# A change to a kernel

A Trainium2 kernel in Tile. Each change is traced through the code before it is run; then its result is given, and at the end why.

## The inputs

The reference program's inputs, by name, type and shape:

~~~text
L0_attn_x: float32 [16, 256, 128]
L0_attn_gamma: float32 [1, 1, 128]
L0_attn_beta: float32 [1, 1, 128]
L0_attn_w_qkv: float32 [128, 384]
L0_attn_w_out: float32 [128, 128]
L0_attn_b_out: float32 [128]
L0_ffn_gate_w: float32 [8, 128]
L0_ffn_w1: float32 [8, 128, 128]
L0_ffn_w2: float32 [8, 128, 128]
L0_ffn_w3: float32 [8, 128, 128]
L0_ffn_sw1: float32 [128, 128]
L0_ffn_sw2: float32 [128, 128]
L0_ffn_sw3: float32 [128, 128]
L0_ffn_expert_bias: float32 [8]
L1_attn_Wq: float32 [128, 1024]
L1_attn_Wk: float32 [128, 1024]
L1_attn_Wv: float32 [128, 1024]
L1_attn_Wo: float32 [1024, 128]
L1_attn_Kq: float32 [16, 64, 64]
L1_attn_Kk: float32 [16, 64, 64]
L1_ffn_Wqkv: float32 [6, 128, 3072]
L1_ffn_q_scale: float32 [6, 64]
L1_ffn_k_scale: float32 [6, 64]
L1_ffn_Wo: float32 [6, 1024, 128]
L1_ffn_ln_g: float32 [6, 128]
L1_ffn_ln_b: float32 [6, 128]
L1_ffn_W1: float32 [6, 128, 682]
L1_ffn_b1: float32 [6, 682]
L1_ffn_W2: float32 [6, 341, 128]
L1_ffn_b2: float32 [6, 128]
~~~

## The kernel

This version passes the check below. Parts that the changes do not touch are left out, as marked.

~~~python
import heapq
from contextlib import ExitStack
from functools import partial
from itertools import zip_longest
import concourse.bass as bass
import concourse.tile as tile
from concourse import mybir
from concourse._compat import with_exitstack
F32 = mybir.dt.float32
I32 = mybir.dt.int32
AF = mybir.ActivationFunctionType
ALU = mybir.AluOpType
AX = mybir.AxisListType
PSUM = bass.MemoryType.PSUM
P = 128
NSEQ = 16
SEQ = 256
TPS = SEQ // P
SPU = 2
NU = NSEQ // SPU
TPU = SPU * TPS
UT = SPU * SEQ
DEPTH = 6
HEADS = 16
DH = 64
WIN = 32
QB = 64
KB = QB + WIN
XW = WIN + SEQ + 1
NB = P // WIN
AHEAD = 3
NEXP = 8
INNER = HEADS * DH
DI = 341
FCH = [(0, 128), (128, 128), (256, 85)]
EPS = 1e-5
FEPS = 1e-12
class Buf:
    def __init__(self, kind):
        self.kind, self.left, self.t, self.slot = kind, 0, None, None
class Step:
    def __init__(self, eng, work, fn, after, takes, uses, rank, table, count):
        self.eng, self.work, self.fn, self.rank = eng, work, fn, rank
        self.count = count
        self.takes, self.uses, self.table = takes, uses, table
        self.next, self.wait = [], 0
        for b in (*takes, *uses):
            b.left += 1
        for s in after:
            s.next.append(self)
            self.wait += 1
class Plan:
    LAG = {"pe": 0.25, "act": 0.15, "dve": 0.12, "pool": 0.15, "sp": 2.0}
    SWITCH = 1.3
    BLOCK, SPAN = 256, 3.6
    def __init__(self, slots):
        self.slots, self.steps, self.tick = slots, [], 0
        self.free = {k: list(range(len(v))) for k, v in slots.items()}
    def step(self, eng, work, fn, after=(), takes=(), uses=(), rank=0, table=None, count=0):
        after = [a for a in after if a is not None]
        s = Step(eng, work, fn, after, takes, uses, rank, table, count)
        self.steps.append(s)
        return s
# ... lines 64 to 69 left out
        half, pair = self.free["half"], self.free["pair"]
# ... lines 71 to 79 left out
    def _give(self, b):
        if b.kind != "bank":
            self.free[b.kind].append(b.slot)
            return
        p, h = b.slot
        half = self.free["half"]
        if (p, 1 - h) in half:
            half.remove((p, 1 - h))
            self.free["pair"].append(p)
        else:
            half.append(b.slot)
    def run(self):
        self.free["half"] = []
        at = {}
        ready = {}
        events = []
        count = 0
# ... lines 97 to 177 left out
    def _dense(self, s, now, past, events):
        room = self.BLOCK - s.count
        for t, c in reversed(past):
            room -= c
            if room < 0:
                wait = t + self.SPAN - s.work
                if wait > now + 1e-6:
                    self.unique -= 1
                    heapq.heappush(events, (wait, self.unique, None))
                    return True
                return False
        return False
    def _fits(self, kinds, k):
        want = kinds.count(k)
        if k == "bank":
            return want <= len(self.free["half"]) + 2 * len(self.free["pair"])
        return want <= len(self.free[k])
class Part:
    pass
def interleave(parts):
    for _ in zip_longest(*parts):
        pass
@with_exitstack
def tile_kernel(ctx: ExitStack, tc: tile.TileContext, a: dict, out: bass.AP):
    nc = tc.nc
    pe, act, dve, pool, sp = nc.tensor, nc.scalar, nc.vector, nc.gpsimd, nc.sync
    const = ctx.enter_context(tc.tile_pool(name="const", bufs=1))
    res = ctx.enter_context(tc.tile_pool(name="res", bufs=1))
    small = ctx.enter_context(tc.tile_pool(name="small", bufs=4))
    def load(pl, shape, src, name, **kw):
        t = pl.tile(shape, F32, name=name, tag=name, **kw)
        sp.dma_start(out=t, in_=src)
        return t
    def load_bc(pl, n, src, name, **kw):
        t = pl.tile([P, n], F32, name=name, tag=name, **kw)
        sp.dma_start(out=t, in_=src.partition_broadcast(P))
        return t
    ident = load(const, [P, P], a["c_ident"], "ident")
    nhalf = const.tile([P, 1], F32, name="nhalf")
    pool.memset(nhalf, -0.5)
    ones_mean = const.tile([P, P], F32, name="ones_mean")
    pool.memset(ones_mean, 1.0 / P)
    def bc(ap, shape, axis):
        return ap.unsqueeze(axis).to_broadcast(shape)
    def rsqrt(o, i, n):
        pool.tensor_tensor(o, i, nhalf.to_broadcast([P, n]), ALU.pow)
    def layernorm(dst, src, n):
        st = small.tile([P, n, 6], F32, name="ln_st", tag=f"ln_st{n}")
        mv = small.tile([P, n, 2], F32, name="ln_mv", tag=f"ln_mv{n}")
        ve = small.tile([P, n], F32, name="ln_ve", tag=f"ln_ve{n}")
        rs = small.tile([P, n], F32, name="ln_rs", tag=f"ln_rs{n}")
        for j in range(n):
            dve.bn_stats(st[:, j, :], src[:, j, :])
            dve.bn_aggr(mv[:, j, :], st[:, j, :])
        dve.tensor_scalar(ve, mv[:, :, 1], EPS, None, ALU.add)
        rsqrt(rs, ve, n)
        for j in range(n):
            dve.tensor_scalar(
                dst[:, j, :], src[:, j, :], mv[:, j, 0:1], rs[:, j : j + 1],
                ALU.subtract, ALU.mult,
            )
    def transpose4(ps, src, n):
        for j in range(n):
            pe.transpose(ps[:, j * P : (j + 1) * P], src[:, j, :], ident)
    def unit_dram(t, u):
        return t[u * SPU : (u + 1) * SPU].rearrange("s (t p) d -> p (s t) d", p=P)
    dr = ctx.enter_context(tc.tile_pool(name="dr", bufs=1, space=bass.MemoryType.DRAM))
    keep = [dr.tile([P, UT], F32, name=f"keep{u}", tag=f"keep{u}") for u in range(NU)]
    xs = [
        res.tile([P, SPU, XW], F32, name=f"xs{u}", tag=f"xs{u}") for u in range(NU)
    ]
    for u in range(NU):
        pool.memset(xs[u][:, :, 0 : WIN + 1], 0.0)
    wp = ctx.enter_context(tc.tile_pool(name="wp", bufs=1))
    def load_attn_weights(wp, i):
        w = {}
        w["qkv"] = load(wp, [P, 3 * INNER], a["L1_ffn_Wqkv"][i], "d_wqkv")
        w["o"] = load(
            wp, [P, 8, P], a["L1_ffn_Wo"][i].rearrange("(c p) d -> p c d", p=P), "d_wo"
        )
        w["sc"] = load_bc(wp, 4 * DH, a["qk_scale"][i], "d_sc")
        return w
    def load_ffn_weights(wp, i):
        w = {}
        w["1"] = load(wp, [P, 2 * DI], a["L1_ffn_W1"][i], "d_w1")
        w["2"] = wp.tile([P, 3, P], F32, name="d_w2")
        sp.dma_start(
            out=w["2"][:, 0:2, :],
            in_=a["L1_ffn_W2"][i, 0:256].rearrange("(c p) d -> p c d", p=P),
        )
        sp.dma_start(out=w["2"][:85, 2, :], in_=a["L1_ffn_W2"][i, 256:DI])
        w["b"] = load(wp, [P, 9], a["d_bias"][i], "d_bias")
        return w
    abc = ctx.enter_context(ExitStack())
    xres = abc.enter_context(tc.tile_pool(name="xres", bufs=1))
    xu = [xres.tile([P, TPU, P], F32, name=f"xu{u}", tag=f"xu{u}") for u in range(NU)]
    with ExitStack() as st:
        wa = st.enter_context(tc.tile_pool(name="wa", bufs=1))
        sa = st.enter_context(tc.tile_pool(name="sa", bufs=2))
        pa = st.enter_context(tc.tile_pool(name="pa", bufs=8, space=PSUM))
        def ps():
            return pa.tile([P, 512], F32, name="pa_t", tag="pa")
        xin = []
        def load_x(u):
            t = sa.tile([P, TPU, P], F32, name="xin", bufs=3)
            sp.dma_start(out=t, in_=unit_dram(a["L0_attn_x"], u))
            xin.append(t)
# ... lines 285 to 292 left out
        for u in range(NU):
# ... lines 294 to 296 left out
            xn = sa.tile([P, TPU, P], F32, name="a_xn")
# ... lines 298 to 300 left out
            xnT = sa.tile([P, UT], F32, name="a_xnT")
# ... lines 302 to 304 left out
            mk = small.tile([P, SPU], F32, name="a_mk")
# ... lines 306 to 308 left out
            ek = sa.tile([P, UT], F32, name="a_ek")
            sk = small.tile([P, SPU], F32, name="a_sk")
# ... lines 311 to 316 left out
            rk = small.tile([P, SPU], F32, name="a_rk")
# ... lines 318 to 320 left out
            qT = sa.tile([P, UT], F32, name="a_qT")
# ... lines 322 to 328 left out
            v4 = sa.tile([P, TPU, P], F32, name="a_v4")
# ... lines 330 to 332 left out
            ek4 = sa.tile([P, TPU, P], F32, name="a_ek4")
            act.copy(ek4.rearrange("p j d -> p (j d)"), pe_k)
            pc = ps()
            cx = sa.tile([P, SPU, P], F32, name="a_cx")
# ... lines 337 to 352 left out
            oT = sa.tile([P, UT], F32, name="a_oT")
# ... lines 354 to 360 left out
            y4 = sa.tile([P, TPU, P], F32, name="a_y4")
# ... lines 362 to 366 left out
    with ExitStack() as st:
        wb = st.enter_context(tc.tile_pool(name="wb", bufs=1))
        sb = st.enter_context(tc.tile_pool(name="sb", bufs=3))
        pb = st.enter_context(tc.tile_pool(name="pb", bufs=8, space=PSUM))
        NE1 = NEXP + 1
        def ps():
            return pb.tile([P, 512], F32, name="pb_t", tag="pb")
# ... lines 374 to 379 left out
        for u in range(NU):
# ... lines 381 to 383 left out
            xt = sb.tile([P, UT], F32, name="b_xT")
# ... lines 385 to 391 left out
            sc = sb.tile([P, TPU, NEXP], F32, name="b_sc")
# ... lines 393 to 395 left out
            bs = sb.tile([P, TPU, NEXP], F32, name="b_bs")
            dve.tensor_tensor(bs, sc, bc(eb, [P, TPU, NEXP], 1), ALU.add)
            sh = [P, TPU, NEXP, NEXP]
            gt = sb.tile(sh, F32, name="b_gt")
            eq = sb.tile(sh, F32, name="b_eq")
# ... lines 401 to 405 left out
            rank = sb.tile([P, TPU, NEXP], F32, name="b_rank")
            dve.tensor_reduce(rank, gt, AX.X, ALU.add)
            s1 = sb.tile([P, TPU, NE1], F32, name="b_s1")
# ... lines 409 to 412 left out
            s2 = sb.tile([P, TPU, NE1], F32, name="b_s2")
            dve.tensor_tensor(s2, s1, s1, ALU.mult)
            r4 = sb.tile([P, TPU, P], F32, name="b_r4")
            for j in range(TPU):
                py = ps()
                xj = xt[:, j * P : (j + 1) * P]
                for g in range(3):
# ... lines 420 to 427 left out
                    h = sb.tile([P, 3, P], F32, name="b_h")
# ... lines 429 to 442 left out
                    hT = sb.tile([P, 3 * P], F32, name="b_hT")
# ... lines 444 to 452 left out
    with ExitStack() as st:
        wc = st.enter_context(tc.tile_pool(name="wc", bufs=1))
        wf = {}
        for nm in ("q", "k"):
            wf[nm] = wc.tile([P, INNER], F32, name=f"c_wf{nm}", tag=f"c_wf{nm}")
        with ExitStack() as pre:
            sp_ = pre.enter_context(tc.tile_pool(name="c_pre", bufs=1))
            pp_ = pre.enter_context(tc.tile_pool(name="c_pps", bufs=2, space=PSUM))
            for nm in ("q", "k"):
                wT = load(sp_, [P, 8, P], a[f"c_w{nm}T"], f"c_w{nm}T")
                kb = sp_.tile([P, 8, P], F32, name=f"c_kb{nm}", tag=f"c_kb{nm}")
# ... lines 464 to 467 left out
                for hf in range(2):
                    pw = pp_.tile([P, 512], F32, name="c_pw")
# ... lines 470 to 475 left out
        wv = load(wc, [P, INNER], a["L1_attn_Wv"], "c_wv")
# ... lines 477 to 480 left out
        sc_ = st.enter_context(tc.tile_pool(name="sc", bufs=2))
        pf_ = st.enter_context(tc.tile_pool(name="pf", bufs=2, space=PSUM))
        pt_ = st.enter_context(tc.tile_pool(name="pt", bufs=2, space=PSUM))
        po_ = st.enter_context(tc.tile_pool(name="po", bufs=1, space=PSUM))
        def ps2():
            return pf_.tile([P, 1024], F32, name="pf_t", tag="pf")
        def ps1():
            return pt_.tile([P, 512], F32, name="pt_t", tag="pt")
        def features(q):
            q.va = sc_.tile([P, TPS, HEADS, DH + 1], F32, name="c_va")
# ... lines 491 to 493 left out
            for t in range(TPS):
# ... lines 495 to 500 left out
                for nm in ("q", "k"):
# ... lines 502 to 506 left out
                    mx = sc_.tile([P, HEADS], F32, name="c_mx")
                    mn = sc_.tile([P, HEADS], F32, name="c_mn")
                    dve.tensor_reduce(mx, f3, AX.X, ALU.max)
                    dve.tensor_reduce(mn, f3, AX.X, ALU.min)
                    e = sc_.tile([P, HEADS, 2, DH], F32, name="c_e")
# ... lines 512 to 515 left out
                    sm = sc_.tile([P, 2 * HEADS], F32, name="c_sm")
# ... lines 517 to 520 left out
                    for g in range(4):
                        if t == 0:
                            q.fT[nm, g] = sc_.tile(
# ... lines 524 to 536 left out
        def combine(q):
            y = sc_.tile([P, TPS, HEADS, DH], F32, name="c_y", bufs=1)
            for g in range(4):
                po = po_.tile([P, 2, 512], F32, name="c_po")
                for k in range(4):
# ... lines 542 to 549 left out
                    A = sc_.tile([P, 3 * P], F32, name="c_A", bufs=3)
# ... lines 551 to 565 left out
                z = sc_.tile([P, TPS, 4], F32, name="c_z")
# ... lines 567 to 573 left out
            for t in range(TPS):
                j = q.s * TPS + t
                yT = sc_.tile([P, 8, P], F32, name="c_yT")
# ... lines 577 to 604 left out
        before = None
        for u in range(NU):
            px = ps1()
            transpose4(px, xu[u], TPU)
            xt = sc_.tile([P, UT], F32, name="c_xT")
            act.copy(xt, px)
            r4 = sc_.tile([P, TPU, P], F32, name="c_r4")
            for s in range(SPU):
                q = Part()
                q.u, q.s, q.xt, q.r4 = u, s, xt, r4
                interleave([features(q)] if before is None else [combine(before), features(q)])
                before = q
        interleave([combine(before)])
    abc.close()
    with ExitStack() as st:
        wps = [wp, st.enter_context(tc.tile_pool(name="wp2", bufs=1))]
        wps = [wp, st.enter_context(tc.tile_pool(name="wp2", bufs=1))]
        cd = st.enter_context(tc.tile_pool(name="cd", bufs=1))
        sd = st.enter_context(tc.tile_pool(name="sd", bufs=4))
        pp = st.enter_context(tc.tile_pool(name="pp", bufs=1, space=PSUM))
        def several(pl, n, shape, name):
            return [pl.tile(shape, F32, name=f"{name}{k}", tag=f"{name}{k}") for k in range(n)]
        win = cd.tile([P, TPS, 2 * WIN], F32, name="d_win")
        for b in range(NB):
            r = slice(b * WIN, (b + 1) * WIN)
            o = (b % 2) * WIN
            sp.dma_start(out=win[r], in_=a["c_win"][r, :, o : o + 2 * WIN])
        rope = load(cd, [P, 2, TPS, 2 * DH], a["c_rope"], "d_rope")
        hs = [P, HEADS, DH]
        slots = {
            "pair": several(pp, 4, [P, 1024], "pp"),
            "kT": several(cd, 2, [P, 8, WIN + SEQ], "d_kT"),
            "qT": several(cd, 3, [P, 8, P], "d_qT"),
            "va": several(cd, 2, [P, NB, 8, DH + 1], "d_va"),
            "sq": several(cd, 2, hs, "d_sq"),
            "t1": several(cd, 4, hs, "d_t1"),
            "t2": several(cd, 2, hs, "d_t2"),
            "e": several(cd, 2, [P, 8, 2, 2 * WIN], "d_e"),
            "eT": several(cd, 2, [P, 8, P], "d_eT"),
            "y": several(cd, 2, [P, 8, 2, DH], "d_y"),
            "oT": several(cd, 2, [P, 8, SEQ], "d_oT"),
            "xc": several(cd, 1, [P, TPU, P], "f_xc"),
            "xn": several(cd, 1, [P, UT], "f_xn"),
            "h": several(cd, 4, [P, UT], "f_h"),
        }
        for kT in slots["kT"]:
            pool.memset(kT[:, :, 0:WIN], 0.0)
        for va in slots["va"]:
            pool.memset(va[:, :, :, DH : DH + 1], 1.0)
        plan = Plan(slots)
        step = plan.step
        def heads(ap):
            return ap.rearrange("p (h d) -> p h d", d=DH)
        def swapped(ap):
            return ap.rearrange("p (h x d) -> p h x d", x=2, d=DH // 2)[:, :, ::-1, :]
        def projections(q, t):
            rank = q.rank + t
            xj = q.x[:, WIN + t * P : WIN + (t + 1) * P]
            o = Part()
            t1s, adds, reds = [], [], []
            def product(qk, pj):
                for hf in range(2):
                    c = qk * INNER + hf * 512
                    pe.matmul(
                        pj.t[:, hf * 512 : (hf + 1) * 512], lhsT=xj,
                        rhs=q.w["qkv"][:, c : c + 512], start=True, stop=True,
                    )
            def first(qk, pj, t1):
                cc = slice(qk * DH, (qk + 1) * DH)
                dve.tensor_tensor(
                    t1.t, heads(pj.t), bc(q.lay.tab[:, 0, t, cc], hs, 1), ALU.mult
                )
            def second(qk, pj, t2):
                cc = slice(qk * DH, (qk + 1) * DH)
                h4 = [P, HEADS, 2, DH // 2]
                dve.tensor_tensor(
                    t2.t.rearrange("p h (x d) -> p h x d", x=2), swapped(pj.t),
                    bc(q.lay.tab[:, 1, t, cc].rearrange("p (x d) -> p x d", x=2), h4, 1),
                    ALU.mult,
                )
            def squares(qk, sq):
                if qk == 0:
                    o.ss = sd.tile([P, 2, HEADS], F32, name="d_ss")
                dve.tensor_reduce(o.ss[:, qk, :], sq.t, AX.X, ALU.add)
            def floor():
                o.ss = o.ss.rearrange("p g h -> p (g h)")
                dve.tensor_scalar(o.ss, o.ss, 1e-24, None, ALU.max)
            def guess():
                o.rn = sd.tile([P, 2 * HEADS], F32, name="d_rn")
                act.activation(o.rn, o.ss, AF.Ln)
                act.activation(o.rn, o.rn, AF.Exp, scale=-0.5)
            def refine():
                r = sd.tile([P, 2 * HEADS], F32, name="d_rt")
                dve.tensor_tensor(r, o.rn, o.rn, ALU.mult)
                dve.scalar_tensor_tensor(r, r, -0.5, o.ss, ALU.mult, ALU.mult)
                dve.scalar_tensor_tensor(o.rn, r, 1.5, o.rn, ALU.add, ALU.mult)
            def scale(qk, t1):
                pool.tensor_tensor(
                    t1.t, t1.t, bc(o.rn[:, qk * HEADS : (qk + 1) * HEADS], hs, 2), ALU.mult
                )
            def turn(t1, pz):
                for c in range(8):
                    pe.transpose(
                        pz.t[:, c * P : (c + 1) * P],
                        t1.t[:, 2 * c : 2 * c + 2, :].rearrange("p h d -> p (h d)"), ident,
                    )
            def put(dst, off, pz):
                act.copy(
                    dst.t[:, :, off : off + P], pz.t.rearrange("p (c n) -> p c n", n=P)
                )
            for qk in range(2):
                pj, sq, t1, t2 = Buf("pair"), Buf("sq"), Buf("t1"), Buf("t2")
                mm = step(
                    "pe", 1.76, partial(product, qk, pj), [*q.ready, *q.loaded, q.gate(t)],
                    [pj], rank=rank, count=8,
                )
                s = step(
                    "act", 0.97,
                    lambda sq=sq, pj=pj: act.activation(sq.t, heads(pj.t), AF.Square),
                    [mm], [sq], [pj], rank,
                )
                a1 = step("dve", 1.14, partial(first, qk, pj, t1), [mm, q.tabbed], [t1], [pj], rank)
                a2 = step("dve", 1.14, partial(second, qk, pj, t2), [mm, q.tabbed], [t2], [pj], rank)
                reds.append(step("dve", 1.14, partial(squares, qk, sq), [s, *reds], [], [sq], rank))
                adds.append(
                    step(
                        "pool", 2.35,
                        lambda t1=t1, t2=t2: pool.tensor_tensor(t1.t, t1.t, t2.t, ALU.add),
                        [a1, a2], [], [t1, t2], rank,
                    )
                )
                t1s.append(t1)
            fl = step("dve", 0.22, floor, reds, rank=rank)
            gu = step("act", 0.45, guess, [fl], rank=rank, table=("exp", 0))
            nm = step("dve", 0.68, refine, [gu], rank=rank)
            if t == 0:
                q.kT = Buf("kT")
            qT = Buf("qT")
            o.done = []
            for qk in range(2):
                dst, off = (q.kT, WIN + t * P) if qk else (qT, 0)
                pz = Buf("pair")
                m = step("pool", 1.9, partial(scale, qk, t1s[qk]), [nm, adds[qk]], [], [t1s[qk]], rank)
                tn = step("pe", 0.88, partial(turn, t1s[qk], pz), [m], [pz], [t1s[qk]], rank, count=16)
                new = [dst] if (qk == 0 or t == 0) else []
                o.done.append(
                    step(
                        "act", 0.97, partial(put, dst, off, pz), [tn], new,
                        [pz] + ([] if new else [dst]), rank,
                    )
                )
            q.turned.append(o.done[1])
            o.qT = qT
            q.tiles.append(o)
        def attention(q, t):
            rank = q.rank + t
            o = q.tiles[t]
            qT, kT = o.qT, q.kT
            pS, e, va, eT, y = Buf("pair"), Buf("e"), Buf("va"), Buf("eT"), Buf("y")
            def scores(g):
                for c in (2 * g, 2 * g + 1):
                    for par in range(2):
                        r = slice(par * DH, (par + 1) * DH)
                        s0 = par * 512 + c * 2 * WIN
                        for b in range(NB):
                            k0 = t * P + b * WIN
                            pe.matmul(
                                pS.t[b * WIN : (b + 1) * WIN, s0 : s0 + 2 * WIN],
                                lhsT=qT.t[r, c, b * WIN : (b + 1) * WIN],
                                rhs=kT.t[r, c, k0 : k0 + 2 * WIN],
                                start=True, stop=True,
                            )
            def mask():
                dve.tensor_tensor(
                    e.t.rearrange("p c a k -> p a c k"),
                    pS.t.rearrange("p (a c k) -> p a c k", a=2, k=2 * WIN),
                    win[:, t, :].unsqueeze(1).unsqueeze(1).to_broadcast([P, 2, 8, 2 * WIN]),
                    ALU.add,
                )
            def top():
                o.m = sd.tile([P, HEADS], F32, name="d_m")
                dve.tensor_reduce(
                    o.m, e.t.rearrange("p c a k -> p (c a) k"), AX.X, ALU.max
                )
            def below():
                e3 = e.t.rearrange("p c a k -> p (c a) k")
                pool.tensor_tensor(e3, e3, bc(o.m, [P, HEADS, 2 * WIN], 2), ALU.subtract)
            def exps():
                ef = e.t.rearrange("p c a k -> p (c a k)")
                act.activation(ef, ef, AF.Exp)
            def values(b2, pv):
                wv = q.w["qkv"][:, 2 * INNER :].rearrange("p (c a d) -> p a c d", a=2, d=DH)
                for j in range(2):
                    x0 = t * P + (2 * b2 + j) * WIN
                    for par in range(2):
                        pe.matmul(
                            pv.t[par * DH : (par + 1) * DH, j * 512 : (j + 1) * 512],
                            lhsT=q.x[:, x0 : x0 + 2 * WIN], rhs=wv[:, par, :, :],
                            start=True, stop=True,
                        )
            def put_values(b2, pv):
                act.copy(
                    va.t[:, 2 * b2 : 2 * b2 + 2, :, 0:DH],
                    pv.t.rearrange("p (j c d) -> p j c d", j=2, d=DH),
                )
            def turn(src, pz):
                for c in range(8):
                    pe.transpose(
                        pz.t[:, c * P : (c + 1) * P],
                        src.t[:, c, :, :].rearrange("p a k -> p (a k)"), ident,
                    )
            def mix(hh, g, po):
                for k in (2 * g, 2 * g + 1):
                    c = 4 * hh + k
                    for par in range(2):
                        r = slice(par * DH, (par + 1) * DH)
                        s0 = par * 512 + k * (DH + 1)
                        for b in range(NB):
                            pe.matmul(
                                po.t[b * WIN : (b + 1) * WIN, s0 : s0 + DH + 1],
                                lhsT=eT.t[r, c, b * WIN : (b + 1) * WIN],
                                rhs=va.t[r, b, c, :], start=True, stop=True,
                            )
            def divide(hh, po):
                o4 = po.t.rearrange("p (a n) -> p a n", a=2)[:, :, : 4 * (DH + 1)].rearrange(
                    "p a (k d) -> p a k d", d=DH + 1
                )
                z = sd.tile([P, 2, 4], F32, name="d_z")
                dve.reciprocal(z, o4[:, :, :, DH])
                dve.tensor_tensor(
                    y.t[:, 4 * hh : 4 * hh + 4, :, :].rearrange("p k a d -> p a k d"),
                    o4[:, :, :, 0:DH], bc(z, [P, 2, 4, DH], 3), ALU.mult,
                )
            def put_out(pz):
                act.copy(
                    q.oT.t[:, :, t * P : (t + 1) * P],
                    pz.t.rearrange("p (c n) -> p c n", n=P),
                )
            sc = []
            for g in range(4):
                sc.append(
                    step(
                        "pe", 0.48, partial(scores, g), [o.done[0], *q.turned[: t + 1], *sc[-1:]],
                        [] if g else [pS], [qT, kT] + ([pS] if g else []), rank, count=64,
                    )
                )
            mk = step("dve", 1.15, mask, sc, [e], [pS], rank)
            tp = step("dve", 1.14, top, [mk], [], [e], rank)
            be = step("pool", 1.95, below, [tp], [], [e], rank)
            ex = step("act", 0.98, exps, [be], [], [e], rank, ("exp", 0))
            q.soft.append(be)
            vs = []
            for b2 in range(NB // 2):
                pv = Buf("pair")
                v = step(
                    "pe", 1.94, partial(values, b2, pv), [*q.ready, *q.loaded, sc[-1]], [pv], [], rank, count=16,
                )
                vs.append(
                    step(
                        "act", 0.97, partial(put_values, b2, pv), [v],
                        [] if b2 else [va], [pv] + ([va] if b2 else []), rank,
                    )
                )
            pz = Buf("pair")
            te = step("pe", 0.88, partial(turn, e, pz), [ex], [pz], [e], rank, count=16)
            pe_ = step(
                "act", 0.97,
                lambda: act.copy(eT.t.rearrange("p c n -> p (c n)"), pz.t), [te], [eT], [pz], rank,
            )
            ds = []
            for hh in range(2):
                po = Buf("pair")
                mx = []
                for g in range(2):
                    mx.append(
                        step(
                            "pe", 0.38, partial(mix, hh, g, po), [pe_, *vs, *mx], [] if g else [po],
                            [eT, va] + ([po] if g else []), rank, count=64,
                        )
                    )
                ds.append(
                    step(
                        "dve", 0.85, partial(divide, hh, po), mx,
                        [] if hh else [y], [po] + ([y] if hh else []), rank,
                    )
                )
            py = Buf("pair")
            ty = step("pe", 0.88, partial(turn, y, py), ds, [py], [y], rank, count=16)
            if t == 0:
                q.oT = Buf("oT")
            q.outs.append(
                step(
                    "act", 0.97, partial(put_out, py), [ty],
                    [] if t else [q.oT], [py] + ([q.oT] if t else []), rank,
                )
            )
        def output(q):
            pr = Buf("bank")
            def product():
                for c in range(8):
                    pe.matmul(
                        pr.t[:, :SEQ], lhsT=q.w["o"][:, c, :], rhs=q.oT.t[:, c, :],
                        start=(c == 0), stop=(c == 7),
                    )
            def add():
                for h2 in range(2):
                    hp = slice(h2 * DH, (h2 + 1) * DH)
                    xo = q.x[hp, WIN + h2 : WIN + h2 + SEQ]
                    dve.tensor_tensor(xo, pr.t[hp, :SEQ], xo, ALU.add)
            rank = q.rank + 1
            mm = step("pe", 3.5, product, [*q.outs, *q.loaded], [pr], [q.oT], rank, count=32)
            return step("dve", 0.9, add, [mm], [], [pr], rank)
        def feed_forward(u, w, after, loaded, rank):
            x = xs[u]
            px, pn, po = Buf("bank"), Buf("bank"), Buf("bank")
            xc, xn = Buf("xc"), Buf("xn")
            gates, firsts, hs_ = [], [], []
            o = Part()
            def turn():
                for s in range(SPU):
                    for t in range(TPS):
                        j = s * TPS + t
                        pe.transpose(
                            px.t[:, j * P : (j + 1) * P],
                            x[:, s, WIN + t * P : WIN + (t + 1) * P], ident,
                        )
            def stats():
                o.mv = sd.tile([P, TPU, 2], F32, name="f_mv")
                stt = sd.tile([P, TPU, 6], F32, name="f_st")
                o.ve = sd.tile([P, TPU], F32, name="f_ve")
                for j in range(TPU):
                    dve.bn_stats(stt[:, j, :], px.t[:, j * P : (j + 1) * P])
                for j in range(TPU):
                    dve.bn_aggr(o.mv[:, j, :], stt[:, j, :])
                dve.tensor_scalar(o.ve, o.mv[:, :, 1], EPS, None, ALU.add)
            def root():
                o.rs = sd.tile([P, TPU], F32, name="f_rs")
                rsqrt(o.rs, o.ve, TPU)
            def centre():
                for j in range(TPU):
                    dve.tensor_scalar(
                        xc.t[:, j, :], px.t[:, j * P : (j + 1) * P], o.mv[:, j, 0:1],
                        o.rs[:, j : j + 1], ALU.subtract, ALU.mult,
                    )
            def affine():
                act.activation(
                    xn.t, pn.t, AF.Identity, bias=w["b"][:, 7:8], scale=w["b"][:, 6:7]
                )
            def inner(g, c, pj):
                c0, n = FCH[c]
                pe.matmul(
                    pj.t[:n, :], lhsT=w["1"][:, g * DI + c0 : g * DI + c0 + n], rhs=xn.t,
                    start=True, stop=True,
                )
            def gelu(c, pj, h):
                n = FCH[c][1]
                act.activation(
                    h.t[:n, :], pj.t[:n, :], AF.Gelu, bias=w["b"][:n, 3 + c : 4 + c]
                )
            def gated(c, pj, h):
                n = FCH[c][1]
                dve.scalar_tensor_tensor(
                    h.t[:n, :], pj.t[:n, :], w["b"][:n, c : c + 1], h.t[:n, :],
                    ALU.add, ALU.mult,
                )
            def outer(hb):
                for c, (_, n) in enumerate(FCH):
                    pe.matmul(
                        po.t, lhsT=w["2"][:n, c, :], rhs=hb[c].t[:n, :],
                        start=(c == 0), stop=(c == 2),
                    )
            def add():
                for h2 in range(2):
                    hp = slice(h2 * DH, (h2 + 1) * DH)
                    xo = x[hp, :, WIN + h2 : WIN + h2 + SEQ]
                    dve.scalar_tensor_tensor(
                        xo, po.t[hp, :].rearrange("p (s n) -> p s n", s=SPU),
                        w["b"][hp, 8:9], xo, ALU.add, ALU.add,
                    )
# ... lines 984 to 999 left out
            for c in range(len(FCH)):
# ... lines 1001 to 1004 left out
                )
            ou = step("pe", 2.58, partial(outer, hb), firsts, [po], hb, rank)
            return step("dve", 1.4, add, [ou], [], [po], rank)
        def make_tables(q, w):
            tab = cd.tile([P, 2, TPS, 2 * DH], F32, name="d_tab", bufs=2)
            for k in range(2):
                dve.tensor_tensor(
                    tab[:, k, :, :], rope[:, k, :, :],
                    bc(w["sc"][:, k * 2 * DH : (k + 1) * 2 * DH], [P, TPS, 2 * DH], 1),
                    ALU.mult,
                )
            q.tab = tab
        class Seq(Part):
            def gate(self, t):
                k = 2 * self.n + t - AHEAD
                return every[k // 2].soft[k % 2] if k >= 0 else None
        every, ffn, last = [], [[None] * NU for _ in range(DEPTH)], {}
        for i in range(DEPTH):
            lay = Part()
            def fetch_a(i=i, lay=lay):
                lay.w.update(load_attn_weights(wps[i % 2], i))
            def fetch_f(i=i, lay=lay):
                lay.wff.update(load_ffn_weights(wps[i % 2], i))
            lay.w, lay.wff = {}, {}
            base = i * NSEQ * TPS
            la = step("sp", 9.0, fetch_a, [last.get(("a", i - 2))], rank=base)
            lf = step("sp", 4.0, fetch_f, [last.get(("f", i - 2))], rank=base)
            lb = step("dve", 0.8, partial(make_tables, lay, lay.w), [la], rank=base)
            for u in range(NU):
                adds = []
                for s in range(SPU):
                    q = Seq()
                    q.n, q.u, q.s = len(every), u, s
                    q.rank = q.n * TPS
                    q.lay = lay
                    q.x = xs[u][:, s, :]
                    q.ready = [ffn[i - 1][u]] if i else []
                    q.loaded, q.tabbed = [la], lb
                    q.turned, q.tiles, q.soft, q.outs = [], [], [], []
                    every.append(q)
                    q.w = lay.w
                    for t in range(TPS):
                        projections(q, t)
                    for t in range(TPS):
                        attention(q, t)
                    adds.append(output(q))
                ffn[i][u] = feed_forward(u, lay.wff, adds, [lf], q.rank + 3.5)
            last["a", i] = adds[-1]
            last["f", i] = ffn[i][NU - 1]
        with tc.manual_schedule():
            plan.run()
        def half(kind, u, h):
            b = slots[kind][u % 2]
            b = b.rearrange("p c a d -> p (c a d)") if len(b.shape) == 4 else b.rearrange("p h d -> p (h d)")
            return b[:, h * UT : (h + 1) * UT]
        for u in range(NU):
            xk, o4 = half("y", u, 0), half("y", u, 1).rearrange("p (j d) -> p j d", d=P)
            xf, r4 = half("t1", u, 0), half("t1", u, 1).rearrange("p (j d) -> p j d", d=P)
            px = slots["pair"][u % 4][:, :UT]
            sp.dma_start(out=xk, in_=keep[u])
            for h2 in range(2):
                hp = slice(h2 * DH, (h2 + 1) * DH)
                act.copy(
                    xf[hp].rearrange("p (s n) -> p s n", s=SPU),
                    xs[u][hp, :, WIN + h2 : WIN + h2 + SEQ],
                )
            transpose4(px, xf.rearrange("p (j n) -> p j n", n=P), TPU)
# ... lines 1072 to 1077 left out
def _constants(np):
# ... lines 1079 to 1090 left out
    c["c_win"] = np.tile(win[:, :, None, :], (1, 1, 4, 1)).reshape(P, TPS, 4 * KB)
    f = np.float32
    half = np.arange(0, DH, 2, dtype=f)
# ... lines 1094 to 1097 left out
    base = ((half + f(0.4 * DH)) / f(1.4 * DH)).astype(f).astype(np.float64)
# ... lines 1099 to 1103 left out
    tab = np.stack(
        [
            np.stack([np.cos(freqs) * scale * qk, np.cos(freqs) / scale], axis=1),
            np.stack([np.sin(freqs) * sign * scale * qk, np.sin(freqs) * sign / scale], axis=1),
        ]
    )
    tab = tab.reshape(2, TPS, P, 2 * DH)
    c["c_rope"] = tab.transpose(2, 0, 1, 3)
    return {n: np.ascontiguousarray(v, dtype=np.float32) for n, v in c.items()}
_PLAIN = [
# ... lines 1114 to 1126 left out
    sc = np.stack([i["L1_ffn_q_scale"], i["L1_ffn_k_scale"]], axis=1)
# ... lines 1128 to 1137 left out
def kernel(**inputs):
# ... lines 1139 to 1143 left out
    args = {
        n: nc.dram_tensor(n, v.shape, mybir.dt.from_np(v.dtype), kind="ExternalInput").ap()
        for n, v in arrays.items()
    }
    out = nc.dram_tensor("out_0", (NSEQ, SEQ, P), F32, kind="ExternalOutput").ap()
# ... lines 1149 to 1153 left out
~~~

## The check

Each version is built for the chip and then run in the instruction-level simulator with its race detector on. The run must end, and the outputs must be finite and agree with the reference within bounds. A version can fail by a data race, a semaphore race, a deadlock, NaN or inf, wrong values, a read of memory that it has not written, or a refusal by the build. The simulator fills memory that was never written with NaN and refuses most reads of bytes that still belong to an earlier tile. Tile gives a tile its slot at its first write; tiles of one tag take their slots in the order in which the code first writes them, while other ready work may be reordered; a deadlock over slots is found when the kernel is built.

## Change 1, to the kernel above

~~~diff
--- before.py
+++ after.py
@@ -249,15 +249,7 @@
     for u in range(NU):
         pool.memset(xs[u][:, :, 0 : WIN + 1], 0.0)
     wp = ctx.enter_context(tc.tile_pool(name="wp", bufs=1))
-    def load_attn_weights(wp, i):
-        w = {}
-        w["qkv"] = load(wp, [P, 3 * INNER], a["L1_ffn_Wqkv"][i], "d_wqkv")
-        w["o"] = load(
-            wp, [P, 8, P], a["L1_ffn_Wo"][i].rearrange("(c p) d -> p c d", p=P), "d_wo"
-        )
-        w["sc"] = load_bc(wp, 4 * DH, a["qk_scale"][i], "d_sc")
-        return w
-    def load_ffn_weights(wp, i):
+    def load_ffn_weights(i):
         w = {}
         w["1"] = load(wp, [P, 2 * DI], a["L1_ffn_W1"][i], "d_w1")
         w["2"] = wp.tile([P, 3, P], F32, name="d_w2")
@@ -620,7 +612,7 @@
         wps = [wp, st.enter_context(tc.tile_pool(name="wp2", bufs=1))]
         wps = [wp, st.enter_context(tc.tile_pool(name="wp2", bufs=1))]
         cd = st.enter_context(tc.tile_pool(name="cd", bufs=1))
-        sd = st.enter_context(tc.tile_pool(name="sd", bufs=4))
+        sd = st.enter_context(tc.tile_pool(name="sd", bufs=6))
         pp = st.enter_context(tc.tile_pool(name="pp", bufs=1, space=PSUM))
         def several(pl, n, shape, name):
             return [pl.tile(shape, F32, name=f"{name}{k}", tag=f"{name}{k}") for k in range(n)]
@@ -635,14 +627,15 @@
             "pair": several(pp, 4, [P, 1024], "pp"),
             "kT": several(cd, 2, [P, 8, WIN + SEQ], "d_kT"),
             "qT": several(cd, 3, [P, 8, P], "d_qT"),
-            "va": several(cd, 2, [P, NB, 8, DH + 1], "d_va"),
+            "va": several(cd, 3, [P, NB, 8 * (DH + 1)], "d_va"),
+            "vs": several(cd, 2, [P, 2, 8 * (DH + 1)], "d_vs"),
             "sq": several(cd, 2, hs, "d_sq"),
             "t1": several(cd, 4, hs, "d_t1"),
             "t2": several(cd, 2, hs, "d_t2"),
             "e": several(cd, 2, [P, 8, 2, 2 * WIN], "d_e"),
             "eT": several(cd, 2, [P, 8, P], "d_eT"),
             "y": several(cd, 2, [P, 8, 2, DH], "d_y"),
-            "oT": several(cd, 2, [P, 8, SEQ], "d_oT"),
+            "oT": several(cd, 3, [P, 8, P], "d_oT"),
             "xc": several(cd, 1, [P, TPU, P], "f_xc"),
             "xn": several(cd, 1, [P, UT], "f_xn"),
             "h": several(cd, 4, [P, UT], "f_h"),
@@ -650,7 +643,11 @@
         for kT in slots["kT"]:
             pool.memset(kT[:, :, 0:WIN], 0.0)
         for va in slots["va"]:
-            pool.memset(va[:, :, :, DH : DH + 1], 1.0)
+            pool.memset(va, 0.0)
+        for vs in slots["vs"]:
+            pool.memset(
+                vs.rearrange("p a (c d) -> p a c d", d=DH + 1)[:, :, :, DH : DH + 1], 1.0
+            )
         plan = Plan(slots)
         step = plan.step
         def heads(ap):
@@ -718,6 +715,8 @@
                     "pe", 1.76, partial(product, qk, pj), [*q.ready, *q.loaded, q.gate(t)],
                     [pj], rank=rank, count=8,
                 )
+                q.read.append(mm)
+                q.lay.uses["qkv"].append(mm)
                 s = step(
                     "act", 0.97,
                     lambda sq=sq, pj=pj: act.activation(sq.t, heads(pj.t), AF.Square),
@@ -760,7 +759,11 @@
             rank = q.rank + t
             o = q.tiles[t]
             qT, kT = o.qT, q.kT
-            pS, e, va, eT, y = Buf("pair"), Buf("e"), Buf("va"), Buf("eT"), Buf("y")
+            pS, e, eT, y = Buf("pair"), Buf("e"), Buf("eT"), Buf("y")
+            pv, vs = Buf("pair"), Buf("vs")
+            if t == 0:
+                q.va = [Buf("va") for _ in range(TPS)]
+            va = q.va[t]
             def scores(g):
                 for c in (2 * g, 2 * g + 1):
                     for par in range(2):
@@ -792,21 +795,36 @@
             def exps():
                 ef = e.t.rearrange("p c a k -> p (c a k)")
                 act.activation(ef, ef, AF.Exp)
-            def values(b2, pv):
-                wv = q.w["qkv"][:, 2 * INNER :].rearrange("p (c a d) -> p a c d", a=2, d=DH)
-                for j in range(2):
-                    x0 = t * P + (2 * b2 + j) * WIN
-                    for par in range(2):
-                        pe.matmul(
-                            pv.t[par * DH : (par + 1) * DH, j * 512 : (j + 1) * 512],
-                            lhsT=q.x[:, x0 : x0 + 2 * WIN], rhs=wv[:, par, :, :],
-                            start=True, stop=True,
+            def values():
+                xj = q.x[:, WIN + t * P : WIN + (t + 1) * P]
+                for hf in range(2):
+                    c = 2 * INNER + hf * 512
+                    pe.matmul(
+                        pv.t[:, hf * 512 : (hf + 1) * 512], lhsT=xj,
+                        rhs=q.w["qkv"][:, c : c + 512], start=True, stop=True,
+                    )
+            def put_values():
+                act.copy(
+                    vs.t.rearrange("p a (c d) -> p c a d", d=DH + 1)[:, :, :, 0:DH],
+                    pv.t.rearrange("p (c a d) -> p c a d", a=2, d=DH),
+                )
+            def deal():
+                for par in range(2):
+                    o, src = par * 2 * WIN, vs.t[:, par, :]
+                    for half in range(2):
+                        n = NB - 1 + half
+                        sp.dma_start(
+                            out=va.t[o + half * WIN : o + (half + 1) * WIN, 1 - half : 1 - half + n]
+                            .rearrange("j b n -> b j n"),
+                            in_=src[: n * WIN].rearrange("(b j) n -> b j n", j=WIN),
                         )
-            def put_values(b2, pv):
-                act.copy(
-                    va.t[:, 2 * b2 : 2 * b2 + 2, :, 0:DH],
-                    pv.t.rearrange("p (j c d) -> p j c d", j=2, d=DH),
-                )
+                if t + 1 < TPS:
+                    sp.dma_start(
+                        out=q.va[t + 1].t.rearrange("(a h j) b n -> h a j b n", a=2, h=2)[0][
+                            :, :, 0, :
+                        ],
+                        in_=vs.t[P - WIN : P].rearrange("j a n -> a j n"),
+                    )
             def turn(src, pz):
                 for c in range(8):
                     pe.transpose(
@@ -823,7 +841,7 @@
                             pe.matmul(
                                 po.t[b * WIN : (b + 1) * WIN, s0 : s0 + DH + 1],
                                 lhsT=eT.t[r, c, b * WIN : (b + 1) * WIN],
-                                rhs=va.t[r, b, c, :], start=True, stop=True,
+                                rhs=va.t[r, b, c * (DH + 1) : (c + 1) * (DH + 1)], start=True, stop=True,
                             )
             def divide(hh, po):
                 o4 = po.t.rearrange("p (a n) -> p a n", a=2)[:, :, : 4 * (DH + 1)].rearrange(
@@ -836,10 +854,18 @@
                     o4[:, :, :, 0:DH], bc(z, [P, 2, 4, DH], 3), ALU.mult,
                 )
             def put_out(pz):
-                act.copy(
-                    q.oT.t[:, :, t * P : (t + 1) * P],
-                    pz.t.rearrange("p (c n) -> p c n", n=P),
-                )
+                act.copy(oT.t, pz.t.rearrange("p (c n) -> p c n", n=P))
+            def product():
+                for c in range(8):
+                    pe.matmul(
+                        pr.t[:, :P], lhsT=q.w["o"][:, c, :], rhs=oT.t[:, c, :],
+                        start=(c == 0), stop=(c == 7),
+                    )
+            def add():
+                for h2 in range(2):
+                    hp = slice(h2 * DH, (h2 + 1) * DH)
+                    xo = q.x[hp, WIN + h2 + t * P : WIN + h2 + (t + 1) * P]
+                    dve.tensor_tensor(xo, pr.t[hp, :P], xo, ALU.add)
             sc = []
             for g in range(4):
                 sc.append(
@@ -853,18 +879,15 @@
             be = step("pool", 1.95, below, [tp], [], [e], rank)
             ex = step("act", 0.98, exps, [be], [], [e], rank, ("exp", 0))
             q.soft.append(be)
-            vs = []
-            for b2 in range(NB // 2):
-                pv = Buf("pair")
-                v = step(
-                    "pe", 1.94, partial(values, b2, pv), [*q.ready, *q.loaded, sc[-1]], [pv], [], rank, count=16,
-                )
-                vs.append(
-                    step(
-                        "act", 0.97, partial(put_values, b2, pv), [v],
-                        [] if b2 else [va], [pv] + ([va] if b2 else []), rank,
-                    )
-                )
+            vm = step("pe", 1.76, values, [*q.ready, *q.loaded, sc[-1]], [pv], [], rank, count=8)
+            ve = step("act", 0.97, put_values, [vm], [vs], [pv], rank)
+            vd = step(
+                "sp", 0.6, deal, [ve], q.va if t == 0 else [],
+                [vs] + ([] if t == 0 else [va]), rank,
+            )
+            q.dealt.append(vd)
+            q.read.append(vm)
+            q.lay.uses["qkv"].append(vm)
             pz = Buf("pair")
             te = step("pe", 0.88, partial(turn, e, pz), [ex], [pz], [e], rank, count=16)
             pe_ = step(
@@ -878,7 +901,7 @@
                 for g in range(2):
                     mx.append(
                         step(
-                            "pe", 0.38, partial(mix, hh, g, po), [pe_, *vs, *mx], [] if g else [po],
+                            "pe", 0.38, partial(mix, hh, g, po), [pe_, *q.dealt, *mx], [] if g else [po],
                             [eT, va] + ([po] if g else []), rank, count=64,
                         )
                     )
@@ -890,30 +913,11 @@
                 )
             py = Buf("pair")
             ty = step("pe", 0.88, partial(turn, y, py), ds, [py], [y], rank, count=16)
-            if t == 0:
-                q.oT = Buf("oT")
-            q.outs.append(
-                step(
-                    "act", 0.97, partial(put_out, py), [ty],
-                    [] if t else [q.oT], [py] + ([q.oT] if t else []), rank,
-                )
-            )
-        def output(q):
-            pr = Buf("bank")
-            def product():
-                for c in range(8):
-                    pe.matmul(
-                        pr.t[:, :SEQ], lhsT=q.w["o"][:, c, :], rhs=q.oT.t[:, c, :],
-                        start=(c == 0), stop=(c == 7),
-                    )
-            def add():
-                for h2 in range(2):
-                    hp = slice(h2 * DH, (h2 + 1) * DH)
-                    xo = q.x[hp, WIN + h2 : WIN + h2 + SEQ]
-                    dve.tensor_tensor(xo, pr.t[hp, :SEQ], xo, ALU.add)
-            rank = q.rank + 1
-            mm = step("pe", 3.5, product, [*q.outs, *q.loaded], [pr], [q.oT], rank, count=32)
-            return step("dve", 0.9, add, [mm], [], [pr], rank)
+            oT, pr = Buf("oT"), Buf("bank")
+            os_ = step("act", 0.97, partial(put_out, py), [ty], [oT], [py], rank)
+            mo = step("pe", 1.8, product, [os_, *q.loaded_o], [pr], [oT], rank, count=32)
+            q.sums.append((add, mo, pr, rank))
+            q.lay.uses["o"].append(mo)
         def feed_forward(u, w, after, loaded, rank):
             x = xs[u]
             px, pn, po = Buf("bank"), Buf("bank"), Buf("bank")
@@ -1021,15 +1025,25 @@
         every, ffn, last = [], [[None] * NU for _ in range(DEPTH)], {}
         for i in range(DEPTH):
             lay = Part()
-            def fetch_a(i=i, lay=lay):
-                lay.w.update(load_attn_weights(wps[i % 2], i))
+            lay.w, lay.wff = {}, {}
+            lay.uses = {"qkv": [], "o": [], "f": []}
+            def fetch_qkv(i=i, lay=lay):
+                lay.w["qkv"] = load(wps[i % 2], [P, 3 * INNER], a["L1_ffn_Wqkv"][i], "d_wqkv")
+            def fetch_sc(i=i, lay=lay):
+                lay.w["sc"] = load_bc(wp, 4 * DH, a["qk_scale"][i], "d_sc")
+            def fetch_o(i=i, lay=lay):
+                lay.w["o"] = load(
+                    wp, [P, 8, P], a["L1_ffn_Wo"][i].rearrange("(c p) d -> p c d", p=P), "d_wo"
+                )
             def fetch_f(i=i, lay=lay):
-                lay.wff.update(load_ffn_weights(wps[i % 2], i))
-            lay.w, lay.wff = {}, {}
+                lay.wff.update(load_ffn_weights(i))
             base = i * NSEQ * TPS
-            la = step("sp", 9.0, fetch_a, [last.get(("a", i - 2))], rank=base)
-            lf = step("sp", 4.0, fetch_f, [last.get(("f", i - 2))], rank=base)
-            lb = step("dve", 0.8, partial(make_tables, lay, lay.w), [la], rank=base)
+            ls = step("sp", 0.3, fetch_sc, last.get(("t", i - 1), []), rank=base)
+            la = step("sp", 6.0, fetch_qkv, last.get(("qkv", i - 2), []), rank=base)
+            lo = step("sp", 3.0, fetch_o, last.get(("o", i - 1), []), rank=base)
+            lf = step("sp", 3.0, fetch_f, last.get(("f", i - 1), []), rank=base)
+            lb = step("dve", 0.8, partial(make_tables, lay, lay.w), [ls], rank=base)
+            last["t", i] = [lb]
             for u in range(NU):
                 adds = []
                 for s in range(SPU):
@@ -1039,18 +1053,20 @@
                     q.lay = lay
                     q.x = xs[u][:, s, :]
                     q.ready = [ffn[i - 1][u]] if i else []
-                    q.loaded, q.tabbed = [la], lb
-                    q.turned, q.tiles, q.soft, q.outs = [], [], [], []
+                    q.loaded, q.loaded_o, q.tabbed = [la], [lo], lb
+                    q.turned, q.tiles, q.soft, q.sums, q.dealt, q.read = [], [], [], [], [], []
                     every.append(q)
                     q.w = lay.w
                     for t in range(TPS):
                         projections(q, t)
                     for t in range(TPS):
                         attention(q, t)
-                    adds.append(output(q))
+                    for add, mo, pr, rank in q.sums:
+                        adds.append(step("dve", 0.6, add, [mo, *q.read], [], [pr], rank))
                 ffn[i][u] = feed_forward(u, lay.wff, adds, [lf], q.rank + 3.5)
-            last["a", i] = adds[-1]
-            last["f", i] = ffn[i][NU - 1]
+                lay.uses["f"].append(ffn[i][u])
+            for k, v in lay.uses.items():
+                last[k, i] = v
         with tc.manual_schedule():
             plan.run()
         def half(kind, u, h):
~~~

### Trace

1. The hunks in order.
   - `load_attn_weights` is removed. `load_ffn_weights(i)` now always uses `wp`: tags `d_w1`, `d_w2`, `d_bias`, one buffer each.
   - Pool `sd` goes from 4 to 6 buffers.
   - Slots: `va` has 3 of `[P, NB, 520]`, a new `vs` has 2 of `[P, 2, 520]`, and `oT` has 3 of `[P, 8, P]`.
   - Memsets: `va` to 0, and the ones column of `vs` to 1.
   - `projections` records `mm` in `q.read` and `lay.uses["qkv"]`.
   - `attention` computes values once per tile. `put_values` writes `vs`, and the DMA step `deal` spreads it into `q.va`.
   - `mix` reads flat columns of `va` and waits on `q.dealt`.
   - The output product and add become per tile (`oT`, `pr`, `q.sums`).
   - The layer loop splits the loads into `ls`, `la`, `lo`, `lf`, and `lb` hangs on `ls`. The `last` keys become `t`, `qkv`, `o`, `f`.

2. Removed names. `load_attn_weights` was called only from `fetch_a`, which is gone. `load_ffn_weights(i)` finds the outer `wp`, and its only printed call passes `i`. `output(q)` and `q.outs` have no remaining printed reader. In `attention`, `pr` and `oT` are bound after `product` and `add` are defined. Those closures run only inside `plan.run()`, so both names are bound by then. `deal` binds its own `o`, which does not disturb the `o.m` used by `top` and `below`.

3. Do the indices of `deal` match `mix`? Window b of tile t needs keys at columns t*128 + 32b to +63, which are local tokens 32(b-1) to 32b+31.
   - Half 0: n = 3, destination blocks 1:4, source tokens 0 to 95. Block 1 gets tokens 0 to 31, as needed.
   - Half 1: n = 4, blocks 0:4, tokens 0 to 127. Block 0 gets tokens 0 to 31 at rows 32 to 63 of each parity.
   - Block 0, half 0 of tile 1 comes from tokens 96 to 127 of tile 0, through the last DMA.

   Logically all rows are covered for t=1. For t=0, rows 0 to 31 and 64 to 95 of block 0 are zero from the memset, or finite leftovers once a slot is reused. They multiply the weight of padded keys, which depends on `c_win`; its construction is partly left out.

4. Are those DMA patterns legal? `"j b n -> b j n"` puts the partition step in the second dimension on the SBUF side, and the source `"(b j) n -> b j n"` steps partitions in two dimensions. The Trainium skill's DMA page says that an SBUF-side pattern whose non-leading dim steps whole partitions builds and runs but mis-addresses on the chip. Whether the simulator follows the flat reading or the chip's is not shown. This remains a possible wrong-values fault, met only if the kernel gets as far as running.

5. Does a `va` slot outlive its readers? For t=0, `vd` takes both bufs of `q.va` in one step. The four `mix` steps of t=0 use `va[0]`; `vd` and the four `mix` steps of t=1 use `va[1]`. With 3 slots, once sequence n finishes its t=0 mixes, two slots are free for sequence n+1. `q.gate(t)` holds a projection until `soft` of three tiles earlier, so sequence n+2 cannot run far ahead of sequence n. No cycle appears in the printed edges.

6. Does the early residual add disturb a tile still being read? `add` with t=0, h2=1 writes columns 33 to 160, and column 160 is the first column of tile 1. Projections and values of tile 1 read columns 160 to 287. The add step waits on `[mo, *q.read]`, built after both tiles have appended their two `mm` and one `vm` each, six in all. That closes it. The feed-forward receives four adds per unit.

7. Weights, one tag at a time, for slot reuse across layers.
   - `d_wqkv`: one slot in each of two pools. `la` of layer 2 waits on `last["qkv", 0]`, every `mm` and `vm` of layer 0. Ordered.
   - `d_wo`: one slot. `lo` of layer 1 waits on all `mo` of layer 0. Ordered.
   - `d_w1` and its companions: one slot each. `lf` of layer 1 waits on every feed-forward's last step in layer 0. Ordered.
   - `d_sc`: one slot. `ls` of layer 1 waits on `last["t", 0] = [lb]`, the only reader. Ordered.

8. The remaining tile of the layer loop is `d_tab`: `tab = cd.tile([P, 2, TPS, 2 * DH], F32, name="d_tab", bufs=2)`. It is written by `lb` and read by `first` and `second` through `q.lay.tab` for all 16 sequences of a layer. What keeps layer 2's write behind layer 0's reads?
   - Before, `la` waited on `last.get(("a", i - 2))`, the last output add of layer i-2, and `lb` waited on `la`. So layer 2's table came after layer 0's attention.
   - Now `ls = step("sp", 0.3, fetch_sc, last.get(("t", i - 1), []), rank=base)` and `lb = step(..., [ls], rank=base)`, with `last["t", i] = [lb]`. The final loop over `lay.uses` has only the keys `qkv`, `o` and `f`, so it adds nothing to `t`.
   - The chain is therefore ls0, lb0, ls1, lb1, ls2, lb2, up to lb5, with no edge from any `a1` or `a2`. `make_tables` is also passed no Buf, so the planner's slot count does not hold it.

9. Would the planner emit lb2 early? Its body is partly left out, but the printed parts order steps by dependencies, slots, engine time and rank. Layer 2 has base 64, layer 0 has ranks 0 to 31. On SP, ls0, la0, lo0, lf0 take about 12.3 µs by their work figures; ls1 and la1 take about 6.3 more; ls2 needs 0.3 after lb1. `lb` costs 0.8 on Vector.

   Layer 0 needs about 14 µs of PE work per tile: 3.52 + 1.92 + 1.76 + 1.76 + 0.88 + 1.52 + 0.88 + 1.8. Over 32 tiles that is roughly 450 µs. Vector work is about 12.5 µs per tile before feed-forward, with waits on other engines, so Vector has gaps. A low-priority ready step fills such a gap long before 450 µs. Only an unseen limit on rank distance would prevent it.

10. What happens once lb2 is emitted? The tiles of tag `d_tab` are first written in the order tab0, tab1, tab2. With two buffers, tab2 needs tab0's slot. Its release depends on all accessors of tab0, which include `first` and `second` of layer 0 tiles not yet emitted. Those are Vector instructions placed after lb2's in the manual schedule. The Trainium skill's PSUM page states that VectorE's queue is strict FIFO. So lb2's write waits for a release that comes only from later instructions of the same queue: a cycle. lb1 alone is harmless, since two buffers hold tab0 and tab1.

11. Other places. Each `vs` slot gets its ones column from the memset, and `put_values` writes only columns 0:DH of each 65, so the ones survive reuse. The product for `mo` writes 128 columns into one bank with `start` on c=0. The values matmuls write 512 columns each, one bank apiece. All these operands fit their engines.

12. Weighing. The partition-stepping DMA of step 4 would show only at run time, as finite wrong values. The `d_tab` slot cycle of steps 8 to 10 would be found when the kernel is built, and it follows on any schedule that fills Vector gaps with ready work. The forecast is a deadlock over the slots of `d_tab`: layer 2's table would be written ahead of layer 0's remaining reads. The uncertainty is the unseen part of `run` and the builder's treatment of the step 4 patterns.

Verdict before the run: it deadlocks (chance of passing: 14 in 100).

### Result

The version deadlocked.

~~~text
DeadlockException: Deadlock detected!
Tile d_sc_9866 (needed by I-9867, InstDMACopy from kernel.py::213) is waiting for a slot of tag 'd_sc' (without tag= or offset=, a tile's tag is its name) of pool 'wp' (bufs=1); all of that tag's slots are held by d_sc_9808.
Tile d_tab_9843 (needed by I-9844, InstTensorTensor from kernel.py::1015) is waiting for a slot of tag 'd_tab' (without tag= or offset=, a tile's tag is its name) of pool 'cd' (bufs=2); all of that tag's slots are held by d_tab_9605, d_tab_9797.
If the tiles on a line above must be live at the same time, raise bufs= for their tag or give some of them another tag.
  line 1165, in kernel: with tile.TileContext(nc) as tc:
~~~

## Trying a fix

Steps 8 to 10 hold. `d_tab_9843`, layer 2's table, needs a slot held by `d_tab_9605` or `d_tab_9797`, before layer 0's last reads. `d_sc_9866` only follows: its slot's holder, `d_sc_9808`, waits for that table's write. `lb` must follow the table readers of layer i-2.

~~~diff
--- before.py
+++ after.py
@@ -725,4 +725,5 @@
                 a1 = step("dve", 1.14, partial(first, qk, pj, t1), [mm, q.tabbed], [t1], [pj], rank)
                 a2 = step("dve", 1.14, partial(second, qk, pj, t2), [mm, q.tabbed], [t2], [pj], rank)
+                q.lay.uses["tab"] += [a1, a2]
                 reds.append(step("dve", 1.14, partial(squares, qk, sq), [s, *reds], [], [sq], rank))
                 adds.append(
@@ -1027,5 +1028,5 @@
             lay = Part()
             lay.w, lay.wff = {}, {}
-            lay.uses = {"qkv": [], "o": [], "f": []}
+            lay.uses = {"qkv": [], "o": [], "f": [], "tab": []}
             def fetch_qkv(i=i, lay=lay):
                 lay.w["qkv"] = load(wps[i % 2], [P, 3 * INNER], a["L1_ffn_Wqkv"][i], "d_wqkv")
@@ -1043,5 +1044,8 @@
             lo = step("sp", 3.0, fetch_o, last.get(("o", i - 1), []), rank=base)
             lf = step("sp", 3.0, fetch_f, last.get(("f", i - 1), []), rank=base)
-            lb = step("dve", 0.8, partial(make_tables, lay, lay.w), [ls], rank=base)
+            lb = step(
+                "dve", 0.8, partial(make_tables, lay, lay.w),
+                [ls, *last.get(("tab", i - 2), [])], rank=base,
+            )
             last["t", i] = [lb]
             for u in range(NU):
~~~

Every `first` and `second` of layer i-2 now precedes `lb` of layer i, so a `d_tab` slot is free for its write, and each `ls` still follows the previous `lb`. No cycle arises, since readers depend only on their own layer's table, and no memory is added. The remaining risks are the partition-stepping DMAs in `deal`, which the build has not yet carried into a run, and SBUF space, which is close to full. Chance of passing: 77 in 100.

The patched version was refused by the build.

~~~text
ValueError: I-9783: the build refuses the DMA traced at kernel.py:817. Dim 1 of its source access pattern on d_vs0_9567, [[33280, 3], [1040, 32], [1, 520]] ([step, count] in elements), steps 1 partition, but only dim 0's step may select partitions of SB. Step partitions in dim 0 only: reorder the other side of the copy instead, or issue one DMA for each step of dim 1.
  line 1171, in kernel: r = run_bass_kernel_spmd(nc, [arrays], core_ids=[0])
~~~

### A second try, on top of the first

The first fault is gone: the slot deadlock no longer shows, and the DMA fault that it hid now does. In the message, the source on `d_vs0_9567` is [[33280, 3], [1040, 32], [1, 520]]. One partition of `vs` holds 2 * 520 = 1040 elements, and 33280 is 32 of them, so dims 0 and 1 both step partitions. The change's `"(b j) n -> b j n"` in `deal` brings that about; the 3 blocks are those of half 0. Its destination, `"j b n -> b j n"`, steps partitions in dim 1 too. The handover DMA for the next tile has the same slip on both sides, in `"(a h j) b n -> h a j b n"` and `"j a n -> a j n"`. Reordering one side cannot serve, since block and row are both partitions of `vs`. This repair issues one DMA per block, and one per parity for the handover.

~~~diff
--- before.py
+++ after.py
@@ -815,16 +815,13 @@
                     for half in range(2):
                         n = NB - 1 + half
+                        for b in range(n):
+                            sp.dma_start(
+                                out=va.t[o + half * WIN : o + (half + 1) * WIN, 1 - half + b, :],
+                                in_=src[b * WIN : (b + 1) * WIN, :],
+                            )
+                    if t + 1 < TPS:
                         sp.dma_start(
-                            out=va.t[o + half * WIN : o + (half + 1) * WIN, 1 - half : 1 - half + n]
-                            .rearrange("j b n -> b j n"),
-                            in_=src[: n * WIN].rearrange("(b j) n -> b j n", j=WIN),
+                            out=q.va[t + 1].t[o : o + WIN, 0, :], in_=src[P - WIN : P, :]
                         )
-                if t + 1 < TPS:
-                    sp.dma_start(
-                        out=q.va[t + 1].t.rearrange("(a h j) b n -> h a j b n", a=2, h=2)[0][
-                            :, :, 0, :
-                        ],
-                        in_=vs.t[P - WIN : P].rearrange("j a n -> a j n"),
-                    )
             def turn(src, pz):
                 for c in range(8):
~~~

Each copy is now 32 partitions by 520 elements on both sides, with partitions in dim 0 only. Each parity gets blocks 1 to 3, blocks 0 to 3, and for tile 0 the handover into block 0, which is the coverage of step 3. The risks are a `deal` of 16 DMAs for tile 0 and 14 for tile 1 where there were 5 and 4, and values never yet compared, the padded rows of block 0 among them. Neither looks likely to fail. Chance of passing: 83 in 100.

The patched version passed the check.

The run confirms both patches together: the slot deadlock and the DMA refusal are gone, and the values agree in the simulator. No run on a chip is shown. Both faults are cured: the table edges name only the readers of the slot's earlier table, and each copy moves the same rows with partitions in dim 0. The price is more DMAs per `deal`: 16 for tile 0 and 14 for tile 1, where there were 5 and 4. SBUF space being close to full was an estimate resting partly on left-out lines.

## Why change 1 failed

A manually scheduled write that takes over a slot must not stand in its engine's queue ahead of a reader of the tile that held it, or ahead of work that such a reader needs. The slot is released only after all those readers, and the queue runs in order. The rule comes from Tile's slot release and the deadlock report. In the passing kernel `lb` waited on `la`, and `la` on `last.get(("a", i - 2))`, the last output add of layer i-2, which kept the third table behind the first one's readers. The change hung `lb` on `ls` alone.

The first run hid a second fault, whose rule the second message states: in an SBUF-side DMA pattern only dim 0 may step partitions. The Trainium skill's DMA page gives the chip's reason: the partition is taken from dim 0, and later steps are applied inside that partition's row. Before the change `put_values` copied straight from `pv` to `va` with `act.copy`, so no such DMA existed.

On a chip. The build stops while the instructions are being ordered, so no program exists and nothing reaches a chip.

The trace in hindsight. The forecast was right; steps 8 to 10 decided it.

Step 9's emission time rested on work figures and the partly omitted `run`; the message settles that the table was emitted early. Its sums hold: 12.3 and 6.3 µs on SP, 14.04 µs of PE work per tile, about 450 µs over 32 tiles. Its ranks 0 to 31 for layer 0 are those of the tiles; the last feed-forward is passed 33.5, still below layer 2's base of 64.

Step 4 found the second fault's patterns, but called it one met only if the kernel gets as far as running, and step 12 expected it "only at run time, as finite wrong values". The build refused the DMA instead, once the deadlock was cured. The patched version keeps the row coverage of step 3 with a DMA for each block, and its values passed.

To carry over. When a load is split and a step loses an indirect wait, list every tile that step writes, its `bufs`, and all its readers. A manually scheduled write must not stand in its queue ahead of the readers of the tile whose slot it takes, or ahead of work that those readers need. Check each new SBUF-side DMA pattern too: only dim 0 may step partitions.
